# Filler matmuls on the tensor engine at three idle stretches (start, before the first expert pass, before the second), with a wait that times the middle one

A Trainium2 kernel in raw Bass, reviewed for correctness before it was run.

## The reference

~~~python
import numpy as np
import jax
import jax.numpy as jnp
def _softmax(x, axis=-1):
    return jax.nn.softmax(x, axis=axis)
def _gelu(x):
    return jax.nn.gelu(x, approximate=True)
def _silu(x):
    return jax.nn.silu(x)
def _sigmoid(x):
    return jax.nn.sigmoid(x)
def _layernorm(x, axis=-1, eps=1e-05):
    m = jnp.mean(x, axis=axis, keepdims=True)
    v = jnp.var(x, axis=axis, keepdims=True)
    return (x - m) / jnp.sqrt(v + eps)
def _scatter_add(tgt, idx, src, axis=0):
    return tgt.at[idx].add(src)
def _segment_sum(src, seg, n):
    return jax.ops.segment_sum(src, seg, n)
kernel_name = 'mk_macaron_d1_jaxref_r8_4f13b4'
def setup_inputs(seed: int=0):
    np.random.seed(seed)
    _w = jnp.asarray
    def _L0_attn_setup():
        import jax, jax.numpy as jnp
        import numpy as np
        E = 128
        H = 16
        D = E // H
        B = 2
        N = 1024
        CHUNK = 128
        LAYER_IDX = 0
        NUM_LAYERS = 12
        EPS = 1e-05
        def _build_slopes(n):
            def po2(m):
                start = 2.0 ** (-2.0 ** (-(np.log2(m) - 3)))
                return [start * start ** i for i in range(m)]
            if np.log2(n).is_integer():
                return po2(n)
            closest = 2 ** int(np.floor(np.log2(n)))
            return po2(closest) + _build_slopes(2 * closest)[0::2][:n - closest]
        def _slope_rate():
            s = np.array(_build_slopes(H), dtype=np.float32)
            s = s * (1.0 - LAYER_IDX / (NUM_LAYERS - 1) + 1e-05)
            return jnp.asarray(s)
        def lightning_attn(q, k, v, s):
            b, h, n, d = q.shape
            nc = n // CHUNK
            idx = jnp.arange(CHUNK, dtype=q.dtype)
            diff = idx[:, None] - idx[None, :]
            mask = jnp.where(diff >= 0, jnp.exp(-s[:, None, None] * diff), 0.0)
            lam_q = jnp.exp(-s[:, None] * (idx + 1.0))
            lam_k = jnp.exp(-s[:, None] * (CHUNK - 1.0 - idx))
            lam_c = jnp.exp(-s * CHUNK)
            def to_chunks(t):
                return t.reshape(b, h, nc, CHUNK, d).transpose(2, 0, 1, 3, 4)
            qc, kc, vc = (to_chunks(q), to_chunks(k), to_chunks(v))
            def step(kv, xs):
                qi, ki, vi = xs
                scores = jnp.einsum('bhid,bhjd->bhij', qi, ki) * mask
                o = jnp.einsum('bhij,bhjd->bhid', scores, vi)
                o = o + lam_q[:, :, None] * jnp.einsum('bhid,bhde->bhie', qi, kv)
                kv = lam_c[:, None, None] * kv + jnp.einsum('bhid,bhie->bhde', ki * lam_k[:, :, None], vi)
                return (kv, o)
            kv0 = jnp.zeros((b, h, d, d), q.dtype)
            _, o = jax.lax.scan(step, kv0, (qc, kc, vc))
            return o.transpose(1, 2, 0, 3, 4).reshape(b, h, n, d)
        key = jax.random.key(seed)
        ks = jax.random.split(key, 8)
        sc = 1.0 / np.sqrt(E)
        return {'x': jax.random.normal(ks[0], (B, N, E), jnp.float32), 'Wq': jax.random.normal(ks[1], (E, E), jnp.float32) * sc, 'Wk': jax.random.normal(ks[2], (E, E), jnp.float32) * sc, 'Wv': jax.random.normal(ks[3], (E, E), jnp.float32) * sc, 'Wo': jax.random.normal(ks[4], (E, E), jnp.float32) * sc, 'gamma': jnp.ones((E,), jnp.float32), 'beta': jnp.zeros((E,), jnp.float32), 'Wg1': jax.random.normal(ks[5], (E, D), jnp.float32) * sc, 'Wg2': jax.random.normal(ks[6], (D, E), jnp.float32) * (1.0 / np.sqrt(D))}
    _L0_attn_in = _L0_attn_setup()
    def _L0_ffn_setup():
        import jax, jax.numpy as jnp
        import numpy as np
        D_MODEL, D_FF, N_EXP = (128, 512, 8)
        key = jax.random.key(seed)
        ks = jax.random.split(key, 8)
        s = lambda fan_in: 1.0 / np.sqrt(fan_in)
        x = jax.random.normal(ks[0], (4, 256, D_MODEL), dtype=jnp.float32)
        Wr = jax.random.uniform(ks[1], (N_EXP, D_MODEL), jnp.float32, -s(D_MODEL), s(D_MODEL))
        br = jax.random.uniform(ks[2], (N_EXP,), jnp.float32, -s(D_MODEL), s(D_MODEL))
        W1 = jax.random.uniform(ks[3], (N_EXP, D_FF, D_MODEL), jnp.float32, -s(D_MODEL), s(D_MODEL))
        b1 = jax.random.uniform(ks[4], (N_EXP, D_FF), jnp.float32, -s(D_MODEL), s(D_MODEL))
        W2 = jax.random.uniform(ks[5], (N_EXP, D_MODEL, D_FF), jnp.float32, -s(D_FF), s(D_FF))
        b2 = jax.random.uniform(ks[6], (N_EXP, D_MODEL), jnp.float32, -s(D_FF), s(D_FF))
        return {'x': x, 'Wr': Wr, 'br': br, 'W1': W1, 'b1': b1, 'W2': W2, 'b2': b2}
    _L0_ffn_in = _L0_ffn_setup()
    _d = {'L0_attn_x': _L0_attn_in['x'], 'L0_attn_Wq': _L0_attn_in['Wq'], 'L0_attn_Wk': _L0_attn_in['Wk'], 'L0_attn_Wv': _L0_attn_in['Wv'], 'L0_attn_Wo': _L0_attn_in['Wo'], 'L0_attn_gamma': _L0_attn_in['gamma'], 'L0_attn_beta': _L0_attn_in['beta'], 'L0_attn_Wg1': _L0_attn_in['Wg1'], 'L0_attn_Wg2': _L0_attn_in['Wg2'], 'L0_ffn_Wr': _L0_ffn_in['Wr'], 'L0_ffn_br': _L0_ffn_in['br'], 'L0_ffn_W1': _L0_ffn_in['W1'], 'L0_ffn_b1': _L0_ffn_in['b1'], 'L0_ffn_W2': _L0_ffn_in['W2'], 'L0_ffn_b2': _L0_ffn_in['b2']}
    _x0 = _d['L0_attn_x']
    _d['L0_attn_x'] = jax.random.normal(jax.random.fold_in(jax.random.key(seed), 1), (4, 1024, 128), dtype=_x0.dtype)
    del _x0
    return _d
def reference(L0_attn_x, L0_attn_Wq, L0_attn_Wk, L0_attn_Wv, L0_attn_Wo, L0_attn_gamma, L0_attn_beta, L0_attn_Wg1, L0_attn_Wg2, L0_ffn_Wr, L0_ffn_br, L0_ffn_W1, L0_ffn_b1, L0_ffn_W2, L0_ffn_b2):
    def _L0_attn_ref(x, Wq, Wk, Wv, Wo, gamma, beta, Wg1, Wg2):
        import jax, jax.numpy as jnp
        import numpy as np
        E = 128
        H = 16
        D = E // H
        B = 2
        N = 1024
        CHUNK = 128
        LAYER_IDX = 0
        NUM_LAYERS = 12
        EPS = 1e-05
        def _build_slopes(n):
            def po2(m):
                start = 2.0 ** (-2.0 ** (-(np.log2(m) - 3)))
                return [start * start ** i for i in range(m)]
            if np.log2(n).is_integer():
                return po2(n)
            closest = 2 ** int(np.floor(np.log2(n)))
            return po2(closest) + _build_slopes(2 * closest)[0::2][:n - closest]
        def _slope_rate():
            s = np.array(_build_slopes(H), dtype=np.float32)
            s = s * (1.0 - LAYER_IDX / (NUM_LAYERS - 1) + 1e-05)
            return jnp.asarray(s)
        def lightning_attn(q, k, v, s):
            b, h, n, d = q.shape
            nc = n // CHUNK
            idx = jnp.arange(CHUNK, dtype=q.dtype)
            diff = idx[:, None] - idx[None, :]
            mask = jnp.where(diff >= 0, jnp.exp(-s[:, None, None] * diff), 0.0)
            lam_q = jnp.exp(-s[:, None] * (idx + 1.0))
            lam_k = jnp.exp(-s[:, None] * (CHUNK - 1.0 - idx))
            lam_c = jnp.exp(-s * CHUNK)
            def to_chunks(t):
                return t.reshape(b, h, nc, CHUNK, d).transpose(2, 0, 1, 3, 4)
            qc, kc, vc = (to_chunks(q), to_chunks(k), to_chunks(v))
            def step(kv, xs):
                qi, ki, vi = xs
                scores = jnp.einsum('bhid,bhjd->bhij', qi, ki) * mask
                o = jnp.einsum('bhij,bhjd->bhid', scores, vi)
                o = o + lam_q[:, :, None] * jnp.einsum('bhid,bhde->bhie', qi, kv)
                kv = lam_c[:, None, None] * kv + jnp.einsum('bhid,bhie->bhde', ki * lam_k[:, :, None], vi)
                return (kv, o)
            kv0 = jnp.zeros((b, h, d, d), q.dtype)
            _, o = jax.lax.scan(step, kv0, (qc, kc, vc))
            return o.transpose(1, 2, 0, 3, 4).reshape(b, h, n, d)
        b, n, e = x.shape
        s = _slope_rate()
        silu = jax.nn.silu
        q = silu(x @ Wq)
        k = silu(x @ Wk)
        v = silu(x @ Wv)
        split = lambda t: t.reshape(b, n, H, D).transpose(0, 2, 1, 3)
        o = lightning_attn(split(q), split(k), split(v), s)
        o = o.transpose(0, 2, 1, 3).reshape(b, n, e)
        mu = jnp.mean(o, axis=-1, keepdims=True)
        var = jnp.var(o, axis=-1, keepdims=True)
        o = (o - mu) * jax.lax.rsqrt(var + EPS) * gamma + beta
        gate = jax.nn.sigmoid(x @ Wg1 @ Wg2)
        return o * gate @ Wo
    def _L0_ffn_ref(x, Wr, br, W1, b1, W2, b2):
        import jax, jax.numpy as jnp
        import numpy as np
        D_MODEL, D_FF, N_EXP = (128, 512, 8)
        B, S, D = x.shape
        xf = x.reshape(-1, D)
        logits = xf @ Wr.T + br
        expert_idx = jnp.argmax(logits, axis=-1)
        h = jax.nn.relu(jnp.einsum('td,efd->etf', xf, W1) + b1[:, None, :])
        y = jnp.einsum('etf,edf->etd', h, W2) + b2[:, None, :]
        out = y[expert_idx, jnp.arange(xf.shape[0])]
        return out.reshape(B, S, D)
    x = L0_attn_x
    x = x + 0.5 * _L0_ffn_ref(_layernorm(x, axis=-1), L0_ffn_Wr, L0_ffn_br, L0_ffn_W1, L0_ffn_b1, L0_ffn_W2, L0_ffn_b2)
    x = x + _L0_attn_ref(_layernorm(x, axis=-1), L0_attn_Wq, L0_attn_Wk, L0_attn_Wv, L0_attn_Wo, L0_attn_gamma, L0_attn_beta, L0_attn_Wg1, L0_attn_Wg2)
    x = x + 0.5 * _L0_ffn_ref(_layernorm(x, axis=-1), L0_ffn_Wr, L0_ffn_br, L0_ffn_W1, L0_ffn_b1, L0_ffn_W2, L0_ffn_b2)
    return x
_drawn_inputs = setup_inputs
def setup_inputs(seed=0):
    import zlib
    import numpy as np
    out = dict(_drawn_inputs(seed))
    spreads = {'L0_attn_gamma': (1.0, 0.2), 'L0_attn_beta': (0.0, 0.1)}
    factors = {'L0_ffn_b1': 2.772}
    for name, (base, spread) in spreads.items():
        noise = np.random.default_rng([zlib.crc32(name.encode()), seed]).standard_normal(out[name].shape)
        drawn = base * np.exp(spread * noise) if base else spread * noise
        out[name] = jnp.asarray(drawn.astype(out[name].dtype))
    for name, factor in factors.items():
        out[name] = (out[name] * factor).astype(out[name].dtype)
    return out
~~~

## The kernel before

This version passed the check below.

Parts that the change does not touch are left out, as marked.

~~~python
from collections import namedtuple
from contextlib import ExitStack
import numpy as np
import concourse.bass as bass
from concourse import mybir
F32 = mybir.dt.float32
BF16 = mybir.dt.bfloat16
I32 = mybir.dt.int32
ALU = mybir.AluOpType
ACT = mybir.ActivationFunctionType
AX_X = mybir.AxisListType.X
P = 128
BATCH, SEQ, D = 4, 1024, 128
STEPS = SEQ // P
TOKEN_TILES = BATCH * STEPS
EXPERTS, FF = 8, 512
FB = FF // P
GROUPS = 2
GROUP_STEPS = STEPS // GROUPS
GROUP_TILES = TOKEN_TILES // GROUPS
SLOT_TILES = GROUP_TILES + EXPERTS - 1
LAYER_TILES = GROUPS * SLOT_TILES
LAYERS = 2
UNITS = LAYERS * GROUPS
NO_TOKEN = BATCH * SEQ
HEADS = 16
HD = D // HEADS
PAIRS = HEADS // 2
UH = HD * HD
UW = HEADS * UH
EPS = 1e-5
ROUND = 1.5 * 2.0 ** 23
RSQRT_MAGIC = float(0x5F3759DF + 0x00800000)
ROOT_3_8 = float(np.sqrt(3 / 8))
CONST = {}
_at = 0
for _name, _width in (("ident", P), ("carry_mask", P), ("decay_q", P), ("decay_k", P), ("decay_c", 1),
                      ("upper", P), ("ones", P), ("not_first", EXPERTS * GROUP_TILES),
                      ("prefer", EXPERTS), ("slot_tile", SLOT_TILES), ("token", TOKEN_TILES)):
    CONST[_name] = (_at, _width)
    _at += _width
CONST_W = _at
Step = namedtuple("Step", "n half par")
Slot = namedtuple("Slot", "n round buf par")
SLOT_BUFS = 4
ROLL = 2 * SLOT_BUFS
BIAS_W = FF + D
# ... lines 48 to 83 left out
def build(nc, x, w1t, bias, w2t, wrt, br, wqkv, wg1t, wg2, wo, gamma, beta, decay, const, out):
    with ExitStack() as ctx:
        def sb(name, shape, dt=F32):
            return ctx.enter_context(nc.sbuf_tensor(name, shape, dt))
        def pb(name, shape=(P, 512)):
            return ctx.enter_context(nc.psum_tensor(name, list(shape), F32))
        def sem(name):
            return ctx.enter_context(nc.semaphore(name))
        def by_slot(name, width, dt):
            return [nc.dram_tensor(f"{name}{g}", (SLOT_TILES * P, width), dt, kind="Internal").ap() for g in range(GROUPS)]
# ... lines 94 to 99 left out
        decay_sb = sb("decay_sb", [P, HEADS * P])
        const_sb = sb("const_sb", [P, CONST_W])
        wr_sb = sb("wr_sb", [P, EXPERTS])
        br_sb = sb("br_sb", [P, EXPERTS])
# ... lines 104 to 122 left out
        qdT = [sb(f"qdT{i}", [P, BATCH * P]) for i in range(2)]
        qS = [sb(f"qS{i}", [P, 512]) for i in range(3)]
        o_in = sb("o_in", [P, BATCH * D])
        o_all = sb("o_all", [P, BATCH * D])
        o_n = sb("o_n", [P, BATCH * D])
        o_nT = sb("o_nT", [P, BATCH * P])
        o_gT = sb("o_gT", [P, BATCH * P])
        carry = sb("carry", [P, BATCH * D])
        carry_new = sb("carry_new", [P, BATCH * D])
        carry_aged = sb("carry_aged", [P, BATCH * D])
        h_pre, h_T = kd, qdT
        slot_x = [carry_aged[:, i * D:(i + 1) * D] for i in range(SLOT_BUFS)]
        slotT = [carry_new[:, i * D:(i + 1) * D] for i in range(2)]
        logits = sb("logits", [P, TOKEN_TILES * EXPERTS])
        onehot = sb("onehot", [P, GROUP_TILES * EXPERTS])
        onehot_bf = sb("onehot_bf", [P, GROUP_TILES * EXPERTS], BF16)
        total = sb("total", [P, GROUP_TILES * EXPERTS])
        upto = sb("upto", [P, GROUP_TILES * EXPERTS])
        place = sb("place", [P, GROUP_TILES * EXPERTS])
        pick = place
        best = sb("best", [P, GROUP_TILES])
        tiles_e = sb("tiles_e", [P, EXPERTS])
        ends_e = sb("ends_e", [P, EXPERTS])
        base_e = sb("base_e", [P, EXPERTS])
        ended = sb("ended", [1, SLOT_TILES * EXPERTS])
        slot_of_f = sb("slot_of_f", [P, GROUP_TILES])
        owner_f = sb("owner_f", [1, SLOT_TILES])
        owner = [sb(f"owner{l}", [1, LAYER_TILES], I32) for l in range(LAYERS)]
        owner_bias = [sb(f"owner_bias{l}", [1, LAYER_TILES], I32) for l in range(LAYERS)]
        slot_of = [sb(f"slot_of{u}", [P, GROUP_TILES], I32) for u in range(UNITS)]
        token = sb("token", [P, TOKEN_TILES], I32)
        token_of = sb("token_of", [P, LAYER_TILES], I32)
        AHEAD, OUTPUT, ROUTED = 0, BATCH, 2 * BATCH
        LN_W = max(3 * BATCH, GROUP_TILES)
        st = sb("st", [P, LN_W, 6])
        mean2, var, yy, tt, uu = (sb(n, [P, LN_W]) for n in ("mean2", "var", "yy", "tt", "uu"))
        rstd = [sb(f"rstd{i}", [P, LN_W]) for i in range(2)]
        shift = [sb(f"shift{i}", [P, LN_W]) for i in range(2)]
        bank = [pb(f"bank{i}") for i in range(8)]
        def cst(name, rows=P):
            a, w = CONST[name]
            return const_sb[0:rows, a:a + w]
        ident = cst("ident")
        per_batch = lambda ap, w=D: ap.rearrange("p (b d) -> p b d", b=BATCH)
        of_step = lambda t, s, w=BATCH * D: t[:, bass.ds(s.n * w, w)]
        x_loaded = [sem(f"x_loaded{c}") for c in range(STEPS)]
        const_loaded, decay_loaded = sem("const_loaded"), sem("decay_loaded")
        router_loaded, attn_w_loaded, expert_w_loaded = sem("router_loaded"), sem("attn_w_loaded"), sem("expert_w_loaded")
        zeroed, slots_cleared = sem("zeroed"), sem("slots_cleared")
        bf_ready, wg_ready, wg_copied = sem("bf_ready"), sem("wg_ready"), sem("wg_copied")
        token_ready, no_token, tokens_cleared = sem("token_ready"), sem("no_token"), sem("tokens_cleared")
        by_layer = lambda name: [sem(f"{name}{l}") for l in range(LAYERS)]
        by_unit = lambda name: [sem(f"{name}{u}") for u in range(UNITS)]
        rn_done, rnT_ready, rnT_copied, rows_kept = sem("rn_done"), sem("rnT_ready"), sem("rnT_copied"), sem("rows_kept")
        logits_ready, logits_added = sem("logits_ready"), sem("logits_added")
        logits_added0 = [sem(f"logits_added0_{g}") for g in range(GROUPS)]
        ln_chain0 = [sem(f"ln_chain0_{g}") for g in range(GROUPS)]
        route_chain, onehot_ready, counts_ready, counts_read, slots_known, owners_known = (
            by_unit("route_chain"), by_unit("onehot_ready"), by_unit("counts_ready"), by_unit("counts_read"),
            by_unit("slots_known"), by_unit("owners_known"))
        rows_sorted, tokens_sorted, tokens_loaded = by_unit("rows_sorted"), by_unit("tokens_sorted"), by_unit("tokens_loaded")
        fetched = [sem(f"fetched{c}") for c in range(STEPS)]
        slot_loaded = [[sem(f"slot_loaded{l}_{b}") for b in range(SLOT_BUFS)] for l in range(LAYERS)]
        slotT_ready, slotT_copied, up_done, b1_added, hT_ready, hT_copied, down_done, b2_added = (
            by_layer("slotT_ready"), by_layer("slotT_copied"), by_layer("up_done"), by_layer("b1_added"),
            by_layer("hT_ready"), by_layer("hT_copied"), by_layer("down_done"), by_layer("b2_added"))
        y_stored = [sem(f"y_stored{g}") for g in range(GROUPS)]
        res_stored, y_scattered = [sem(f"res_stored{g}") for g in range(GROUPS)], sem("y_scattered")
        ln_chain, ln_ready, xn_done, xnT_ready, xnT_copied = (
            sem("ln_chain"), sem("ln_ready"), sem("xn_done"), sem("xnT_ready"), sem("xnT_copied"))
        qkv_ready, qkv_done, gate_ready, gate_done = sem("qkv_ready"), sem("qkv_done"), sem("gate_ready"), sem("gate_done")
        outer_done, kd_done, qT_ready, qdT_done = sem("outer_done"), sem("kd_done"), sem("qT_ready"), sem("qdT_done")
        state_ready, qS_done, o_in_done = sem("state_ready"), sem("qS_done"), sem("o_in_done")
        inter_ready, o_done, delta_ready, delta_masked, carry_done = (
            sem("inter_ready"), sem("o_done"), sem("delta_ready"), sem("delta_masked"), sem("carry_done"))
        on_done, onT_ready, onT_copied, gated, wo_ready, res_done = (
            sem("on_done"), sem("onT_ready"), sem("onT_copied"), sem("gated"),
            sem("wo_ready"), sem("res_done"))
        b2_halved, carry_aged_done = sem("b2_halved"), sem("carry_aged_done")
        first_outer_done, table_loaded = sem("first_outer_done"), sem("table_loaded")
        TURNS = range(-1, STEPS)
        ln_turn = lambda k: max(k + 1, 0)
        LAST_RES_AT = 4
        TOKENS_AT = [1, SLOT_TILES + 7]
        EARLY_SCATTERS = 11
        ROUTE_TURN = GROUP_STEPS - 1 + 3
        slotT_bank, up_bank, hT_bank, down_bank = bank[0], bank[1], bank[2], bank[6]
        counts_bank = bank[5]
        router_bank = [bank[4], bank[7]]
        SECOND_ROLL = SLOT_TILES - 3
        FIRST_ROLL = [2 * SLOT_BUFS, SECOND_ROLL]
        ROLL_END = [SECOND_ROLL + 2 * ROLL, SECOND_ROLL + 3 * ROLL]
        pass_edges = lambda l: ([FIRST_ROLL[l] + ROLL] if l == 0 else []) + [FIRST_ROLL[l], SECOND_ROLL, SECOND_ROLL + ROLL, ROLL_END[l]]
        SMALL = 11
        def outer_product(eng, n, half, b):
            w = HEADS // 2
            at = b * 3 * D + half * w * HD
            k_ = qkv[n % 2][:, at + D:at + D + w * HD].unsqueeze(2).to_broadcast([P, w * HD, HD])
            v_ = (qkv[n % 2][:, at + 2 * D:at + 2 * D + w * HD].rearrange("p (h e) -> p h e", e=HD)
                  .unsqueeze(2).to_broadcast([P, w, HD, HD]))
            u_ = outer[n % 2][:, b * UW + half * w * UH:b * UW + (half + 1) * w * UH]
            return eng.tensor_tensor(u_.rearrange("p (h d e) -> p h d e", d=HD, e=HD),
                                     k_.rearrange("p (h d) e -> p h d e", d=HD), v_, ALU.mult)
        block = ctx.enter_context(nc.Block())
        @block.sync
        def _(sp):
            x_v = x.rearrange("(b c p) d -> p c b d", b=BATCH, p=P)
            out_v = out.rearrange("(b c p) d -> p c b d", b=BATCH, p=P)
            res_v = res[:, :].rearrange("p (c b d) -> p c b d", c=STEPS, b=BATCH)
            for c in range(STEPS):
                sp.dma_start(res_v[:, c], x_v[:, c]).then_inc(x_loaded[c], 16)
            sp.wait_ge(zeroed, 1)
            for g in range(GROUPS):
                sp.dma_start(slots_in[g].rearrange("(t p) d -> p t d", p=P),
                             zeros.rearrange("p (t d) -> p t d", d=D)).then_inc(slots_cleared, 16)
            sp.wait_ge(no_token, 1)
            for g in range(GROUPS):
                sp.dma_start(slot_tokens[g].rearrange("(p t) o -> p (t o)", p=P),
                             token_of[:, 0:SLOT_TILES]).then_inc(tokens_cleared, 16)
            AHEAD_LOADS = 5
            def experts(l):
                def load(s, g):
                    wait(sp, slotT_ready[l], s.n - SLOT_BUFS + 1)
                    sp.dma_start(slot_x[s.buf], slots_in[g][bass.ds((s.n - g * SLOT_TILES) * P, P), :]).then_inc(slot_loaded[l][s.buf], 16)
                def store(t, g):
                    sp.wait_ge(b2_added[l], t + 1)
                    sp.dma_start(slots_out[g][bass.ds((t - g * SLOT_TILES) * P, P), :],
                                 slot_y[:, bass.ds(t * D, D)]).then_inc(y_stored[g], 16)
                def load_tokens(g):
                    u = GROUPS * l + g
                    sp.wait_ge(tokens_sorted[u], 16 * GROUP_TILES)
                    sp.dma_start(token_of[:, g * SLOT_TILES:(g + 1) * SLOT_TILES],
                                 slot_tokens[g].rearrange("(t p) o -> p (t o)", p=P),
                                 allow_slow_non_contiguous=True).then_inc(tokens_loaded[u], 16)
                def move(k, it=0):
                    if l == 1 and k == LAST_RES_AT:
                        store_res(STEPS - 2)
                        store_res(STEPS - 1)
                    if l == 1 and k in TOKENS_AT:
                        load_tokens(TOKENS_AT.index(k))
                    if k + AHEAD_LOADS < LAYER_TILES:
                        load(slot(k + AHEAD_LOADS, it), int(k + AHEAD_LOADS >= SLOT_TILES))
                    if l == 0:
                        if k >= 0:
                            store(slot(k, it).n, int(k >= SLOT_TILES))
                sp.wait_ge(rows_sorted[GROUPS * l], 16 * GROUP_TILES)
                rolled(sp, move, -AHEAD_LOADS, SLOT_BUFS if l == 0 else SLOT_TILES - AHEAD_LOADS, SLOT_TILES - AHEAD_LOADS,
                       SLOT_TILES - AHEAD_LOADS, by=ROLL)
                sp.wait_ge(rows_sorted[GROUPS * l + 1], 16 * GROUP_TILES)
                rolled(sp, move, SLOT_TILES - AHEAD_LOADS, SLOT_TILES if l == 0 else TOKENS_AT[1] + 1,
                       LAYER_TILES - AHEAD_LOADS, LAYER_TILES, by=ROLL)
            experts(0)
            def store_res(c):
                sp.wait_ge(res_done, c + 1)
                sp.dma_start(out_v[:, c], res_v[:, c]).then_inc(res_stored[c // GROUP_STEPS], 16)
            for c in range(STEPS - 2):
                store_res(c)
            sp.wait_ge(carry_done, STEPS)
            experts(1)
            sp.wait_ge(y_scattered, 16 * LAYER_TILES)
        @block.gpsimd
        def _(pool):
# ... lines 285 to 287 left out
            def sort_rows(u):
# ... lines 289 to 292 left out
                for t in range(GROUP_TILES):
                    at = (u % GROUPS * GROUP_TILES + t) * D
                    pool.indirect_dma_start(
                        slots_in[u % GROUPS], bass.IndirectOffsetOnAxis(ap=slot_of[u][:, t:t + 1], axis=0),
                        normed[:, at:at + D], None).then_inc(rows_sorted[u], 16)
            def sort_tokens(u):
                pool.wait_ge(token_ready, 1)
# ... lines 300 to 366 left out
        def _(act):
            act.dma_start(const_sb[:, :], const).then_inc(const_loaded, 16)
            act.dma_start(wr_sb[:, :], wrt).then_inc(router_loaded, 16)
            act.dma_start(br_sb[:, :], br.partition_broadcast(P)).then_inc(router_loaded, 16)
# ... lines 371 to 709 left out
            def turn_small(k, first, end, lo, hi):
                for i in range(first, end):
                    small(i, lo, hi, k % 2, ln_chain, ln_turn(k) * (SMALL + 1), ln_ready)
            def output_stats(k):
                dve.wait_ge(o_done, k)
                return tile_stats(OUTPUT, lambda b: o_all[:, b * D:(b + 1) * D])
            def residual_stats(k):
                residual(step(k - 2))
                dve.wait_ge(res_done, k - 1)
                tile_stats(ROUTED, res_tile(k - 2)).then_inc(ln_chain, 1)
            def router_bias(s):
                dve.wait_ge(logits_ready, STEPS + s + 1)
                add_router_bias(s * BATCH * EXPERTS, bank[4], BATCH, logits_added)
            def first_outer():
                dve.wait_ge(qkv_done, BATCH)
                for b in range(BATCH):
                    last = outer_product(nc.vector, 0, 0, b)
                last.then_inc(first_outer_done, 1)
            def attention(k):
                here = step(k)
                if k >= 0:
                    cols = []
                    if k + 2 < STEPS:
                        dve.wait_ge(fetched[k + 2], 16 * BATCH)
                        last = tile_stats(AHEAD, res_tile(k + 2))
                        cols.append(AHEAD)
                    if 0 <= k - 1:
                        last = output_stats(k)
                        cols.append(OUTPUT)
                    times_q(here, 0)
                    if 0 <= k - 2:
                        residual_stats(k)
                        cols.append(ROUTED)
                    else:
                        last.then_inc(ln_chain, 1)
                    lo, hi = min(cols), max(cols) + BATCH
                    for h in range(PAIRS):
                        turn_small(k, 2 * h, min(2 * h + 1, SMALL + 1), lo, hi)
                        if h + 1 < PAIRS:
                            times_q(here, h + 1)
                        turn_small(k, 2 * h + 1, min(2 * h + 2, SMALL + 1), lo, hi)
                        sum_d(here, h)
                if k == -1:
                    first_outer()
                if k + 1 < STEPS:
                    front(step(k + 1))
                if 0 <= k:
                    if k + 1 < STEPS:
                        mask_delta(here)
                    join(here)
                if 0 <= k - 1:
                    gate(step(k - 1))
                if 0 <= k - 3:
                    router_bias(k - 3)
            dve.wait_ge(const_loaded, 16)
            nc.vector.tensor_copy(upper_bf[:, :], cst("upper"))
            nc.vector.tensor_copy(ones_bf[:, :], cst("ones")).then_inc(bf_ready, 1)
            dve.wait_ge(router_loaded, 32)
            nc.vector.tensor_copy(token[:, :], cst("token")).then_inc(token_ready, 1)
            route_stats(0)
            normalise_first_group()
            route_stats(1)
            for g in range(GROUPS):
                dve.wait_ge(logits_ready, (g + 1) * GROUP_STEPS)
                add_router_bias(g * GROUP_TILES * EXPERTS, router_bank[g], GROUP_TILES, logits_added0[g])
                route(g)
            dve.wait_ge(expert_w_loaded, 48)
            b2_ = biases[:, :].rearrange("p (e w) -> p e w", e=EXPERTS)[:, :, FF:BIAS_W]
            nc.vector.tensor_scalar(b2_, b2_, 0.5, None, ALU.mult).then_inc(b2_halved, 1)
            dve.wait_ge(b2_halved, 1)
            dve.wait_ge(slots_cleared, 16 * GROUPS)
            expert_pass(0)
            for k in TURNS:
                attention(k)
                if k == ROUTE_TURN:
                    route(2)
            expert_pass(1)
        @block.tensor
        def _(pe):
            mm = nc.tensor.matmul
            def transpose4(dst, src, done):
                for b in range(BATCH):
                    last = nc.tensor.transpose(dst[:, b * P:(b + 1) * P], src(b), ident)
                last.then_inc(done, 1)
            def route_product(r, par, dst, at):
                pe.wait_ge(rnT_copied, r + 1)
                for b in range(BATCH):
                    last = mm(dst[:, at + b * EXPERTS:at + (b + 1) * EXPERTS], rnT[par][:, b * P:(b + 1) * P], wr_sb[:, :],
                              start=True, stop=True)
                last.then_inc(logits_ready, 1)
            def route_counts(u):
                pe.wait_ge(onehot_ready[u], 1)
                n = GROUP_TILES * EXPERTS
                mm(counts_bank[:, 0:n], upper_bf[:, :], onehot_bf[:, :], start=True, stop=True)
                mm(counts_bank[:, n:2 * n], ones_bf[:, :], onehot_bf[:, :], start=True, stop=True).then_inc(counts_ready[u], 1)
            def expert_pass(l):
                experts = Experts(pe, owner[l], (EXPERTS - 1) * FF)
                def slot_transpose(s):
                    pe.wait_ge(slot_loaded[l][s.buf], 16 * (s.round + 1))
                    wait(pe, slotT_copied[l], s.n)
                    nc.tensor.transpose(slotT_bank[:, 0:P], slot_x[s.buf], ident).then_inc(slotT_ready[l], 1)
                def up(s, e):
                    pe.wait_ge(slotT_copied[l], s.n + 1)
                    wait(pe, b1_added[l], s.n)
                    mm(up_bank[:, :], slotT[s.par], w1_sb[:, bass.ds(e, FF)],
                       start=True, stop=True).then_inc(up_done[l], 1)
                def h_transpose(s):
                    pe.wait_ge(b1_added[l], s.n + 1)
                    wait(pe, hT_copied[l], s.n)
                    for f in range(FB):
                        last = nc.tensor.transpose(hT_bank[:, f * P:(f + 1) * P],
                                                   h_pre[s.par][:, f * P:(f + 1) * P], ident)
                    last.then_inc(hT_ready[l], 1)
                def down(s, e):
                    pe.wait_ge(hT_copied[l], s.n + 1)
                    wait(pe, b2_added[l], s.n)
                    for f in range(FB):
                        last = mm(down_bank[:, 0:D], h_T[s.par][:, f * P:(f + 1) * P],
                                  w2_sb[:, bass.ds(e + f * D, D)], start=(f == 0), stop=(f == FB - 1))
                    last.then_inc(down_done[l], 1)
                def stages(k, it=0):
                    if 0 <= k < LAYER_TILES:
                        up(slot(k, it), experts.of(slot(k, it), k))
                    if 0 <= k - 2:
                        e_down = experts.of(slot(k - 2, it), k - 2)
                    if k + 1 < LAYER_TILES and k + 1 not in pass_edges(l):
                        experts.of(slot(k + 1, it), k + 1)
                    if 0 <= k - 1 < LAYER_TILES:
                        h_transpose(slot(k - 1, it))
                    if k + 1 < LAYER_TILES:
                        slot_transpose(slot(k + 1, it))
                    if 0 <= k - 2:
                        down(slot(k - 2, it), e_down)
                    if k in between:
                        between[k]()
                route = lambda s: route_product(STEPS + s, s % 2, bank[4], 0)
                between = {LAYER_TILES: lambda: norm_transpose(step(0))} if l == 0 else {
                    0: lambda: route(5),
                    2: lambda: out_transpose(step(7)), 4: lambda: (out_product(step(7)), route_transpose(step(6))),
                    5: lambda: route(6), 9: lambda: route_transpose(step(7)), 10: lambda: route(7),
                    11: lambda: route_counts(3)}
                if l == 1:
                    out_product(step(6))
                    route_transpose(step(5))
                    pe.wait_ge(qS_done, STEPS * PAIRS)
                pe.wait_ge(owners_known[GROUPS * l], 1)
                rolled(pe, stages, -1, FIRST_ROLL[l], SLOT_TILES, SLOT_TILES - 3, by=ROLL, edge=experts.forget)
                pe.wait_ge(owners_known[GROUPS * l + 1], 1)
                rolled(pe, stages, SECOND_ROLL, SECOND_ROLL, ROLL_END[l], LAYER_TILES + 2, by=ROLL, edge=experts.forget)
            def norm_transpose(s):
                pe.wait_ge(xn_done, BATCH * (s.n + 1))
                wait(pe, qdT_done, s.n)
                transpose4(bank[5], lambda b: xn[s.par][:, b * D:(b + 1) * D], xnT_ready)
            def project(s, b):
                pe.wait_ge(xnT_copied, s.n + 1)
                wait(pe, qkv_done, BATCH * s.n + b - 1)
                if b == 0:
                    wait(pe, onT_copied, s.n - 2)
                if b == 1:
                    wait(pe, logits_added, s.n - 4)
                mm(bank[3 + b % 2][:, 0:3 * D], xnT[s.par][:, b * P:(b + 1) * P], wqkv_sb[:, :],
                   start=True, stop=True).then_inc(qkv_ready, 1)
            def gate_product(s):
                if s.n == 0:
                    pe.wait_ge(b2_added[0], LAYER_TILES)
                wait(pe, delta_masked, s.n)
                mm(bank[6][:, :], wg_sb[:, :], xnT[s.par][:, :], start=True, stop=True).then_inc(gate_ready, 1)
            def state_product(s, h):
                if s.n == 0 and h == 0:
                    pe.wait_ge(first_outer_done, 1)
                if s.n > 0 or h >= PAIRS // 2:
                    pe.wait_ge(outer_done, 2 * s.n + h // (PAIRS // 2))
                before = PAIRS * s.n + h - 3 if h >= 3 else PAIRS * (s.n - 1) + 6 + h if h < 2 else PAIRS * (s.n - 1) + 5
                wait(pe, qS_done, before + 1)
                for a in range(2):
                    u = outer[s.par][:, :].rearrange("p (b w) -> p b w", b=BATCH)[:, :, (2 * h + a) * UH:(2 * h + a + 1) * UH]
                    to = bank[h % 3][:, :].rearrange("p (b a w) -> p b a w", b=BATCH, a=2)[:, :, a, :]
                    last = mm(to, decay_sb[:, (2 * h + a) * P:(2 * h + a + 1) * P], u, start=True, stop=True)
                last.then_inc(state_ready, 1)
            def inter_product(s):
                pe.wait_ge(qdT_done, s.n + 1)
                pe.wait_ge(carry_done, s.n + 1)
                wait(pe, res_done, s.n - 1)
                for b in range(BATCH):
                    last = mm(bank[7][:, b * D:(b + 1) * D], qdT[s.par][:, b * P:(b + 1) * P], carry[:, b * D:(b + 1) * D],
                              start=True, stop=True)
                last.then_inc(inter_ready, 1)
            def carry_product(s):
                pe.wait_ge(kd_done, s.n + 1)
                pe.wait_ge(gate_done, s.n + 1)
                for b in range(BATCH):
                    v_ = qkv[s.par][:, b * 3 * D + 2 * D:(b + 1) * 3 * D]
                    last = mm(bank[6][:, b * D:(b + 1) * D], kd[s.par][:, b * D:(b + 1) * D], v_, start=True, stop=True)
                last.then_inc(delta_ready, 1)
            def q_transpose(s):
                pe.wait_ge(qkv_done, BATCH * (s.n + 1))
                transpose4(bank[5], lambda b: qkv[s.par][:, b * 3 * D:b * 3 * D + D], qT_ready)
            def out_transpose(s):
                pe.wait_ge(on_done, BATCH * (s.n + 1))
                wait(pe, onT_copied, s.n)
                transpose4(bank[3], lambda b: o_n[:, b * D:(b + 1) * D], onT_ready)
            def out_product(s):
                pe.wait_ge(gated, s.n + 1)
                pe.wait_ge(o_done, min(s.n + 2, STEPS))
                for b in range(BATCH):
                    last = mm(bank[7][:, b * D:(b + 1) * D], o_gT[:, b * P:(b + 1) * P], wo_sb[:, :], start=True, stop=True)
                last.then_inc(wo_ready, 1)
            def route_transpose(s):
                pe.wait_ge(rn_done, BATCH * (s.n + 1))
                wait(pe, logits_added, s.n)
                transpose4(bank[4], lambda b: rn[s.par][:, b * D:(b + 1) * D], rnT_ready)
            def attention(k):
                cur, nxt = step(k), step(k + 1)
                has_cur, has_nxt = 0 <= k < STEPS, 0 <= k + 1 < STEPS
                for h in range(PAIRS):
                    if has_cur:
                        state_product(cur, h)
                    if h == 0 and 0 <= k - 2 < STEPS:
                        out_product(step(k - 2))
                    if has_nxt:
                        if h == 0 and k >= 0:
                            norm_transpose(nxt)
                        if 1 <= h <= BATCH:
                            project(nxt, h - 1)
                        if h == BATCH + 2:
                            q_transpose(nxt)
                    if has_cur and h == BATCH + 1:
                        gate_product(cur)
                    if 0 <= k - 3 and h == BATCH + 2:
                        route_transpose(step(k - 3))
                if has_cur:
                    inter_product(cur)
                    if k + 1 < STEPS:
                        carry_product(cur)
                if 0 <= k - 3:
                    s = step(k - 3)
                    route_product(STEPS + s.n, s.par, bank[4], 0)
                if 0 <= k - 1 < STEPS:
                    out_transpose(step(k - 1))
            pe.wait_ge(const_loaded, 16)
            pe.wait_ge(router_loaded, 32)
            for g in range(GROUPS):
                for k in range(GROUP_STEPS + 1):
                    r = g * GROUP_STEPS + k
                    if k < GROUP_STEPS:
                        pe.wait_ge(rows_kept, r + 1)
                        wait(pe, rnT_copied, r - 1)
                        transpose4(bank[r % 2], lambda b: normed[:, (r * BATCH + b) * D:(r * BATCH + b + 1) * D], rnT_ready)
                    if k >= 1:
                        route_product(r - 1, (r - 1) % 2, router_bank[g], (k - 1) * BATCH * EXPERTS)
                if g == 0:
                    pe.wait_ge(bf_ready, 1)
                    route_counts(0)
            pe.wait_ge(counts_read[0], 1)
            route_counts(1)
            pe.wait_ge(attn_w_loaded, 16 * 6)
            mm(bank[7][:, 0:D], wg1_sb[:, :], wg2_sb[:, :], start=True, stop=True).then_inc(wg_ready, 1)
            pe.wait_ge(expert_w_loaded, 48)
            pe.wait_ge(wg_copied, 1)
            expert_pass(0)
            pe.wait_ge(decay_loaded, 16)
            for k in TURNS:
                attention(k)
                if k == ROUTE_TURN:
                    pe.wait_ge(qdT_done, k + 2)
                    route_counts(2)
                    pe.wait_ge(counts_read[2], 1)
            expert_pass(1)
def head_slopes():
    start = 2.0 ** (-2.0 ** (-(np.log2(HEADS) - 3)))
    s = np.array([start * start ** i for i in range(HEADS)], dtype=np.float32)
    return (s * np.float32(1.0 + 1e-05)).astype(np.float64)
def constants():
    s, i = head_slopes(), np.arange(P, dtype=np.float64)
    diff = i[None, :] - i[:, None]
    decay = np.where(diff >= 0, np.exp(-s[:, None, None] * np.maximum(diff, 0)), 0.0)
    per_row = np.repeat(s, HD)
    head = np.arange(P) // HD
    parts = {
        "ident": np.eye(P),
        "carry_mask": head[:, None] == head[None, :],
        "decay_q": np.exp(-per_row[:, None] * (i[None, :] + 1)),
        "decay_k": np.exp(-per_row[None, :] * (P - 1 - i[:, None])),
        "decay_c": np.exp(-per_row[:, None] * P),
        "upper": diff > 0,
        "ones": np.ones((P, P)),
        "not_first": np.tile((np.arange(EXPERTS * GROUP_TILES) % GROUP_TILES != 0)[None, :], (P, 1)),
        "prefer": np.tile((EXPERTS - np.arange(EXPERTS))[None, :], (P, 1)),
        "token": i[:, None] + P * (np.arange(STEPS)[:, None] + STEPS * np.arange(BATCH)[None, :]).reshape(1, -1),
        "slot_tile": np.tile(np.arange(SLOT_TILES)[None, :], (P, 1)),
    }
    const = np.concatenate([np.asarray(parts[n], dtype=np.float64) for n in CONST], axis=1).astype(np.float32)
    return decay.transpose(1, 0, 2).reshape(P, HEADS * P).astype(np.float32), const
def kernel(**inputs):
    import concourse.bacc as bacc
    from concourse.bass_utils import run_bass_kernel_spmd
    a = {k: np.asarray(v) for k, v in inputs.items()}
    decay, const = constants()
    w2 = a["L0_ffn_W2"].reshape(EXPERTS, D, FB, P)
    arrays = {
        "x": a["L0_attn_x"].reshape(BATCH * SEQ, D),
        "w1t": a["L0_ffn_W1"].transpose(2, 0, 1).reshape(D, EXPERTS * FF),
        "bias": np.concatenate([a["L0_ffn_b1"], a["L0_ffn_b2"]], axis=1).reshape(EXPERTS * BIAS_W),
        "w2t": w2.transpose(3, 0, 2, 1).reshape(P, EXPERTS * FB * D),
        "wrt": a["L0_ffn_Wr"].T,
        "br": a["L0_ffn_br"],
        "wqkv": np.concatenate([a["L0_attn_Wq"], a["L0_attn_Wk"], a["L0_attn_Wv"]], axis=1),
        "wg1t": a["L0_attn_Wg1"].T,
        "wg2": a["L0_attn_Wg2"],
        "wo": a["L0_attn_Wo"],
        "gamma": a["L0_attn_gamma"].reshape(D, 1),
        "beta": a["L0_attn_beta"].reshape(D, 1),
        "decay": decay,
        "const": const,
    }
    nc = bacc.Bacc("TRN2", target_bir_lowering=False, num_devices=1)
    arrays = {f"in_{k}": np.ascontiguousarray(v) for k, v in arrays.items()}
    args = [nc.dram_tensor(k, v.shape, mybir.dt.from_np(v.dtype), kind="ExternalInput").ap() for k, v in arrays.items()]
    out = nc.dram_tensor("out_x", (BATCH * SEQ, D), F32, kind="ExternalOutput").ap()
    build(nc, *args, out)
    r = run_bass_kernel_spmd(nc, [arrays], core_ids=[0])
    return r.results[0]["out_x"].reshape(BATCH, SEQ, D)
~~~

## The change

The tensor engine's clock falls back when the array sits idle, so the first real matmuls after a long wait run at half rate. The change adds `keep_warm(count)`, which multiplies the identity by the first 512 constant columns into `bank[3]`, a bank with no live data at those points, and throws the result away. Eight such matmuls run while the router weights load, four before the first expert pass, and three before the second. The middle burst is held until most of the first group's rows have been scattered, so that it ends about when the first slot arrives.

~~~diff
--- before.py
+++ after.py
@@ -199,8 +199,9 @@
             sem("on_done"), sem("onT_ready"), sem("onT_copied"), sem("gated"),
             sem("wo_ready"), sem("res_done"))
         b2_halved, carry_aged_done = sem("b2_halved"), sem("carry_aged_done")
         first_outer_done, table_loaded = sem("first_outer_done"), sem("table_loaded")
+        WARM0, WARM1, WARM2 = 8, 4, 3
         TURNS = range(-1, STEPS)
         ln_turn = lambda k: max(k + 1, 0)
         LAST_RES_AT = 4
         TOKENS_AT = [1, SLOT_TILES + 7]
@@ -786,8 +787,11 @@
             expert_pass(1)
         @block.tensor
         def _(pe):
             mm = nc.tensor.matmul
+            def keep_warm(count):
+                for _ in range(count):
+                    mm(bank[3][:, :], ident, const_sb[:, 0:512], start=True, stop=True)
             def transpose4(dst, src, done):
                 for b in range(BATCH):
                     last = nc.tensor.transpose(dst[:, b * P:(b + 1) * P], src(b), ident)
                 last.then_inc(done, 1)
@@ -850,8 +854,9 @@
                     11: lambda: route_counts(3)}
                 if l == 1:
                     out_product(step(6))
                     route_transpose(step(5))
+                    keep_warm(WARM2)
                     pe.wait_ge(qS_done, STEPS * PAIRS)
                 pe.wait_ge(owners_known[GROUPS * l], 1)
                 rolled(pe, stages, -1, FIRST_ROLL[l], SLOT_TILES, SLOT_TILES - 3, by=ROLL, edge=experts.forget)
                 pe.wait_ge(owners_known[GROUPS * l + 1], 1)
@@ -946,8 +951,9 @@
                     route_product(STEPS + s.n, s.par, bank[4], 0)
                 if 0 <= k - 1 < STEPS:
                     out_transpose(step(k - 1))
             pe.wait_ge(const_loaded, 16)
+            keep_warm(WARM0)
             pe.wait_ge(router_loaded, 32)
             for g in range(GROUPS):
                 for k in range(GROUP_STEPS + 1):
                     r = g * GROUP_STEPS + k
@@ -965,8 +971,10 @@
             pe.wait_ge(attn_w_loaded, 16 * 6)
             mm(bank[7][:, 0:D], wg1_sb[:, :], wg2_sb[:, :], start=True, stop=True).then_inc(wg_ready, 1)
             pe.wait_ge(expert_w_loaded, 48)
             pe.wait_ge(wg_copied, 1)
+            pe.wait_ge(rows_sorted[0], 16 * (GROUP_TILES - 4))
+            keep_warm(WARM1)
             expert_pass(0)
             pe.wait_ge(decay_loaded, 16)
             for k in TURNS:
                 attention(k)
~~~

## The check

The check is the build for the chip, then a run in the instruction-level simulator with its race detector on. The run must end, and the outputs must be finite and agree with the reference within bounds. The ways it can end:

A. it passes
B. a data race: two accesses to the same memory (SBUF, PSUM or DRAM) that nothing orders, a PSUM bank conflict among them
C. a semaphore race: a wait that different increments can meet, or an increment or clear that is not ordered with a wait and can change what the wait sees
D. deadlock or hang: instructions wait on each other for ever, whether the build finds the cycle, the simulator stops, or the run times out
E. NaN or inf turns up in an output or on the way
F. wrong values: finite, but they differ from the reference by more than the check allows
G. a read of memory that was never written or still holds another tile's data, or an access out of bounds
H. the build refuses the kernel: no space, an operand or instruction that the hardware rules do not allow, or a check of the builder such as low-precision accumulation
I. the chip stops the program with an error

## The review, before the run

**Operands.** `const_sb[:, 0:512]` covers `ident`, `carry_mask`, `decay_q` and `decay_k`, 4 × 128 columns. `CONST_W` is larger, so the read is in bounds. The output is 512 fp32, exactly one PSUM bank. `pe.wait_ge(const_loaded, 16)` precedes the first use, and no visible code writes `const_sb` afterwards. Shapes and dtypes are safe.

**`bank[3]`, WARM0 and WARM1.** The first expert pass uses banks 0, 1, 2 and 6, and bank 5 for `norm_transpose(step(0))`. Routing uses 0, 1, 4, 5 and 7, and the gate-weight product uses 7. The first real use of bank 3 is `project(step(0), 0)`, later on the same engine and with `start=True`. Nothing visible reads bank 3 before that. Safe.

**`bank[3]`, WARM2.** The last earlier writer is `out_transpose(step(6))` in `attention(7)`. `out_product(step(6))` runs just before the burst and waits `gated, 7`. Gating consumes the copy of that transpose, so the bank 3 read should be finished. The copy code is left out, but the chain follows from `onT_copied` and `gated`. The projections of step 7 were drained by `q_transpose`, which waits `qkv_done, 32`. The next writer, `out_transpose(step(7))`, is later on the tensor engine. Safe.

**Back-to-back writes of one bank.** The burst rewrites bank 3 with no wait between matmuls. The Trainium skill's TensorE page says matmuls start and complete in program order. The four accumulating matmuls in `down` already share a bank without waits. Small risk.

**Deadlock.** `rows_sorted[0]` climbs to 16 × 16 = 256, and the new threshold is 16 × 12 = 192. The scatters need group 0's routing, whose `route_counts(0)` the tensor engine has already issued. The first slot load on `sp` needs the full 256 anyway. The wait adds no cycle.

**Values.** The products are discarded and every later group in bank 3 starts fresh. No number changes.

**The new wait itself.** This is the place that deserves the least trust: `pe.wait_ge(rows_sorted[0], 16 * (GROUP_TILES - 4))`. In `sort_rows`, sixteen `pool.indirect_dma_start(...)` calls each do `.then_inc(rows_sorted[u], 16)`, with no wait between them in the loop. All sixteen can be in flight at once on one semaphore.

Reaching 192 therefore does not mean that scatters 0 to 11 have landed. Any twelve completions, or on the chip a mixture of +1 steps from all sixteen transfers, can add up to 192. The skill's DMA page says two DMAs through the same queue are not ordered in completion, and that with a shared semaphore an intermediate value does not tell which transfers are done. Only the total of 256 has one meaning.

The rest of the kernel keeps to that rule wherever it is visible:
- `sp` waits `rows_sorted` only at `16 * GROUP_TILES`.
- `tokens_sorted`, `expert_w_loaded` (48), `router_loaded` (32) and `fetched` (`16 * BATCH`) are waited at their totals.
- `x_loaded` has one semaphore per chunk, although one queue issues all the chunks.
- `slot_loaded` has one semaphore per buffer, and a buffer's next load waits for `slotT_ready` first.

The new line is the only visible wait at a partial count over unordered DMA increments. The burst reads no scattered row, so no data depends on the wait. A race detector that checks semaphores judges the wait by its increments, however, and this one can be met by different sets of them. It would pass only if the detector treats DMAs of one queue as completing in order.

Chances: A 17%, B 5%, C 73%, D 2%, E 0.5%, F 0.5%, G 0.5%, H 1%, I 0.5%.

Forecast: C

## The result

The version failed with a semaphore race.

~~~text
SemaphoreRace: PE (I-5125) waits for semaphore $155 rows_sorted0 >= 192, which can be met by Pool (I-531) (incremented it to 16), Pool (I-534) (incremented it to 32), Pool (I-537) (incremented it to 48), Pool (I-540) (incremented it to 64), Pool (I-543) (incremented it to 80), Pool (I-546) (incremented it to 96), Pool (I-549) (incremented it to 112), Pool (I-552) (incremented it to 128), Pool (I-555) (incremented it to 144), Pool (I-558) (incremented it to 160), Pool (I-561) (incremented it to 176), Pool (I-564) (incremented it to 192) and also by Pool (I-543) (incremented it to 80), Pool (I-546) (incremented it to 96), Pool (I-549) (incremented it to 112), Pool (I-552) (incremented it to 128), Pool (I-555) (incremented it to 144), Pool (I-558) (incremented it to 160), Pool (I-561) (incremented it to 176), Pool (I-564) (incremented it to 192), Pool (I-567) (incremented it to 208), Pool (I-570) (incremented it to 224), Pool (I-573) (incremented it to 240), Pool (I-576) (incremented it to 256): on hardware the wait may pass after either.
~~~

## The repair

A later version passed the same check. Against the failing version:

~~~diff
--- before.py
+++ after.py
@@ -966,19 +966,19 @@
                 if g == 0:
                     pe.wait_ge(bf_ready, 1)
                     route_counts(0)
             pe.wait_ge(counts_read[0], 1)
             route_counts(1)
             pe.wait_ge(attn_w_loaded, 16 * 6)
             mm(bank[7][:, 0:D], wg1_sb[:, :], wg2_sb[:, :], start=True, stop=True).then_inc(wg_ready, 1)
             pe.wait_ge(expert_w_loaded, 48)
             pe.wait_ge(wg_copied, 1)
-            pe.wait_ge(rows_sorted[0], 16 * (GROUP_TILES - 4))
+            pe.wait_ge(rows_sorted[0], 16 * GROUP_TILES)
             keep_warm(WARM1)
             expert_pass(0)
             pe.wait_ge(decay_loaded, 16)
             for k in TURNS:
                 attention(k)
                 if k == ROUTE_TURN:
                     pe.wait_ge(qdT_done, k + 2)
                     route_counts(2)
                     pe.wait_ge(counts_read[2], 1)
~~~

## Why

**The fault.** The new line `pe.wait_ge(rows_sorted[0], 16 * (GROUP_TILES - 4))` waits for a partial total of a semaphore that many unordered DMAs share. `GROUP_TILES` is 32 / 2 = 16, so the threshold is 16 × 12 = 192, which is the `rows_sorted0 >= 192` of the message.

The increments come from the loop `for t in range(GROUP_TILES):` in `sort_rows`. Each trip issues one `pool.indirect_dma_start(...)` with `.then_inc(rows_sorted[u], 16)`, and nothing in the loop body waits between trips. So sixteen scatters may be in flight together. Their increments total 16 × 16 = 256.

**How the message arises.** The tool lists sixteen different Pool instructions, I-531 to I-576 in steps of three, with running totals 16 to 256. Trip t therefore carries the total 16 × (t + 1).

The first set in the message is I-531 to I-564, the first twelve trips, 12 × 16 = 192. The second set is I-543 to I-576, the last twelve trips, also 192, with the first four scatters not counted at all. Both meet the wait and nothing orders one before the other. This is what "on hardware the wait may pass after either" reports. Being issued earlier on the same engine did not count as having completed earlier.

No data hangs on the wait. `keep_warm` reads only `const_sb` and writes only `bank[3]`. The line was a timing device, yet the check judges the wait by its increments, whatever it protects.

**The repair.** The single changed line raises the threshold to `16 * GROUP_TILES`, 256. With sixteen increments of 16 there is only one set that reaches 256, namely all of them, so the wait has one meaning. This removes the cause at that wait; it does not hide it. It is the same threshold that `sp` uses in `sp.wait_ge(rows_sorted[GROUPS * l], 16 * GROUP_TILES)` for `l == 0`.

The rest of the change stays as it was: the three `keep_warm` bursts, `WARM0, WARM1, WARM2 = 8, 4, 3`, and the use of `bank[3]`. Since the later version passed with them, they had nothing to do with the failure.

The price is in the timing. The middle burst now starts no earlier than when all sixteen scatters of the first group have landed, the same count that `sp` waits for before the pass's slot loads. It no longer leads that moment by up to four scatters.

**Not settled.** No run above shows times, so it is open whether the later burst still helps, or whether any of the three bursts does. Giving the last four scatters a semaphore of their own, so that the first twelve could be waited for at their full total, would allow an earlier start; the waits for all sixteen, at 256, would then have to change too (not run).

## On a chip

The race is real on a chip: the Trainium skill's DMA page says DMAs of one queue are not ordered in completion and that an intermediate value of a shared semaphore does not tell which data has landed. By the code shown the harm would be limited to the moment the warm-up burst starts, because the burst touches no scattered row and the slot loads wait for the full 256 on `sp`. No chip run is shown.

## The review in hindsight

The review was right, and for the reason the tool gives. The deciding step was to leave aside what the wait guards and ask which increments can add up to 192: "All sixteen can be in flight at once on one semaphore", then "Any twelve completions ... can add up to 192". Comparing the new line with every other visible `rows_sorted` wait, all at `16 * GROUP_TILES`, confirmed that it broke the kernel's own habit.

The review held back on one point, that it would pass "only if the detector treats DMAs of one queue as completing in order". The message closes that: its second set leaves out the first four scatters. The findings that the `bank[3]` bursts and the deadlock question were safe are borne out by the later version, which passed with the bursts unchanged and with an even higher threshold.

## What to carry to other kernels

When several DMAs in flight increment one semaphore, wait only for the sum of all of them; a lower threshold can be met by different subsets, even if one queue issued them in order. Check this also for waits added purely for timing, since the race detector objects even where no data depends on the wait. For an early signal on part of a batch, issue the later DMAs only after a wait for the full count of the earlier ones, or give that part its own semaphore, as this kernel does with `x_loaded`.
